# A change to a kernel

A Trainium2 kernel in Tile for eight cores. Each change is traced through the code before it is run; then its result is given, and at the end why.

## The inputs

From the reference program:

~~~python
kernel_name = 'mk_xattn_ffn_d1_seqx_r4_a4951e'
~~~

The reference program's inputs, by name, type and shape, before any split over the cores:

~~~text
x: bfloat16 [32, 112, 512]
ctx_512: bfloat16 [32, 375, 128]
L0_xattn_Wq: bfloat16 [512, 512]
L0_xattn_Wkv_expand: bfloat16 [1024, 128]
L0_xattn_Wout: bfloat16 [512, 512]
L0_ffn_gate_w: bfloat16 [8, 512]
L0_ffn_expert_fc1: bfloat16 [8, 352, 512]
L0_ffn_expert_fc2: bfloat16 [8, 352, 512]
L0_ffn_expert_proj: bfloat16 [8, 512, 352]
L0_ffn_shared_fc1: bfloat16 [1408, 512]
L0_ffn_shared_fc2: bfloat16 [1408, 512]
L0_ffn_shared_proj: bfloat16 [512, 1408]
L0_ffn_shared_gate_w: bfloat16 [1, 512]
~~~

## The kernel

This version passes the check below.

~~~python
import contextlib
import math
import concourse.bass as bass
from concourse import mybir
from concourse.libnrt import PhysicalAddress, get_dma_mask_from_physical, logical_to_physical_core_id
BF = mybir.dt.bfloat16
F32 = mybir.dt.float32
U32 = mybir.dt.uint32
ACT = mybir.ActivationFunctionType
ALU = mybir.AluOpType
AX = mybir.AxisListType
CAP = 160
FULL = 448
REST = 96
NB = 4
S = 112
D8 = ("core_a", "core_b", "hbm")
def input_shard_spec():
    return {
        "x": (D8, None, None),
        "ctx_512": (D8, None, None),
        "L0_ffn_expert_fc1": (D8, None, None),
        "L0_ffn_expert_fc2": (D8, None, None),
        "L0_ffn_expert_proj": (None, D8, None),
        "L0_ffn_shared_fc1": (D8, None),
        "L0_ffn_shared_fc2": (D8, None),
        "L0_ffn_shared_proj": (D8, None),
    }
def kernel(tc, ins, outs):
    nc = tc.nc
    x, ctx = ins["x"], ins["ctx_512"]
    Wq, Wkv, Wout = ins["L0_xattn_Wq"], ins["L0_xattn_Wkv_expand"], ins["L0_xattn_Wout"]
    gw, sgw = ins["L0_ffn_gate_w"], ins["L0_ffn_shared_gate_w"]
    ef1, ef2, ep = ins["L0_ffn_expert_fc1"], ins["L0_ffn_expert_fc2"], ins["L0_ffn_expert_proj"]
    sf1, sf2, sp = ins["L0_ffn_shared_fc1"], ins["L0_ffn_shared_fc2"], ins["L0_ffn_shared_proj"]
    out = outs[0]
    xs_d = nc.dram_tensor("xs_d", [8 * FULL, 512], BF)
    o_d = nc.dram_tensor("o_d", [8 * FULL, 512], BF)
    cnt = [0]
    def evac(o, i):
        cnt[0] += 1
        if cnt[0] % 2:
            nc.scalar.copy(o, i)
        else:
            nc.vector.tensor_copy(o, i)
    with (
        tc.sbuf_pool(name="const", bufs=1) as cp,
        tc.sbuf_pool(name="wts", bufs=1) as wp,
        tc.psum_pool(name="ps", bufs=8) as pp,
        contextlib.ExitStack() as stack,
    ):
        def mmtile(shape, dt=F32):
            return pp.tile(shape, dt, name="mm", tag="mm", bufs=8)
        evA = wp.tile([128, 8, 2, 4, 176], BF, name="evA")
        evB = wp.tile([128, 8, 2, 4, 352], BF, name="evB")
        evC = wp.tile([128, 8, 4, 3, 2, 64], BF, name="evC")
        evD = wp.tile([128, 8, 11, 64], BF, name="evD")
        evL = wp.tile([128, 2, 4, 3, 128], BF, name="evL")
        ident = cp.tile([128, 128], BF, name="ident")
        ones = cp.tile([128, 128], BF, name="ones")
        triu = cp.tile([S, S], BF, name="triu")
        iota8 = cp.tile([S, 8], F32, name="iota8")
        iotaE = cp.tile([S, 8], F32, name="iotaE")
        xsb = cp.tile([S, NB, 512], BF, name="xsb")
        gwT = cp.tile([128, 4, 9], BF, name="gwT")
        oh = cp.tile([S, NB, 2, 8], F32, name="oh")
        msel = cp.tile([S, NB, 8], BF, name="msel")
        top = cp.tile([S, NB, 8], F32, name="top")
        tix = cp.tile([S, NB, 8], U32, name="tix")
        lg = cp.tile([S, NB, 9], F32, name="lg")
        rowE = cp.tile([1, 8], BF, name="rowE")
        jk = cp.tile([S, NB, 2, 8], F32, name="jk")
        exw = cp.tile([S, NB, 8], F32, name="exw")
        es = cp.tile([S, NB, 1], F32, name="es")
        wts = cp.tile([S, NB, 2], F32, name="wts")
        sig = cp.tile([S, NB, 1], F32, name="sig")
        slot = cp.tile([S, NB, 2], U32, name="slot")
        last = cp.tile([REST, 8], F32, name="last")
        most = cp.tile([1, 1], F32, name="most")
        mostu = cp.tile([1, 1], U32, name="mostu")
        mnD = cp.tile([128, 11, 64], BF, name="mnD")
        halfc = cp.tile([S, 2], F32, name="halfc")
        nc.vector.memset(halfc[:], -0.5)
        ecst = cp.tile([S, 1, 1], F32, name="ecst")
        nc.vector.memset(ecst[:], math.e)
        nc.scalar.preload_act_table_set("natural_log_exp_and_others")
        def rstd_of(stat_in, n, pool, tag, bufs=1):
            st = pool.tile([S, n, 6], F32, name="st" + tag, bufs=bufs)
            mv = pool.tile([S, n, 2], F32, name="mv" + tag, bufs=bufs)
            rs = pool.tile([S, n, 1], F32, name="rs" + tag, bufs=bufs)
            for i in range(n):
                nc.vector.bn_stats(st[:, i, :], stat_in[i])
                nc.vector.bn_aggr(mv[:, i, :], st[:, i, :])
            nc.gpsimd.tensor_scalar_add(rs[:], mv[:, :, 1:2], 1e-5)
            nc.gpsimd.tensor_tensor(rs[:, :, 0], rs[:, :, 0], halfc[:, 0:n], ALU.pow)
            return mv, rs
        if True:
            stack2 = stack.enter_context(contextlib.ExitStack())
            ap = stack2.enter_context(tc.sbuf_pool(name="attn", bufs=1))
            ctxT = ap.tile([128, FULL], BF, name="ctxT")
            wkT = ap.tile([128, 1024], BF, name="wkT")
            woT = ap.tile([128, 4, 512], BF, name="woT")
            qT = ap.tile([128, 4, FULL], BF, name="qT")
            kT = ap.tile([128, 4, FULL], BF, name="kT")
            vv = ap.tile([S, NB, 16, 32], BF, name="vv")
            E = ap.tile([128, 16, S], BF, name="E")
            mask4 = ap.tile([S, 1, S], BF, name="mask4")
            Mt = [ap.tile([S, 128], BF, name="Mt%d" % b) for b in range(NB)]
            mp = stack.enter_context(tc.sbuf_pool(name="mid", bufs=1, side="right", reuse_waits="tile"))
            wq2 = mp.tile([128, 2, 4, 512], BF, name="wq2", tag="tx")
            xnT = mp.tile([128, 4, FULL], BF, name="xnT", tag="txn")
            rawB = mp.tile([88, 2, 4, 512], BF, name="rawB", tag="ths", padded_shape=[128, 2, 4, 616])
            wor = mp.tile([128, 4, 512], BF, name="wor", tag="two")
            sp_ = stack2.enter_context(tc.sbuf_pool(name="start", bufs=1))
            stack.enter_context(tc.manual_schedule())
            def raw(shape, name):
                return sp_.tile(shape, BF, name=name)
            wqr, wqT = wq2[:, 0], wq2[:, 1]
            ctxr = raw([S, NB, 128], "ctxr")
            wkr = raw([128, 8, 128], "wkr")
            xns = [sp_.tile([S, 512], BF, name="xn", tag="xn", bufs=4) for b in range(NB)]
            rawA = raw([88, 2, 2, 512], "rawA")
            mnA = raw([128, 2, 4, 176], "mnA")
            gr = sp_.tile([S, 512], BF, name="gr", tag="xn", bufs=4)
            rawC = raw([128, 4, 352], "rawC")
            rawD = raw([128, 4, 128], "rawD")
            rawE = raw([64, 8, 48], "rawE")
            rawF = raw([64, 3, 8, 16], "rawF")
            mnB = raw([128, 2, 4, 352], "mnB")
            mnC = raw([128, 4, 3, 2, 64], "mnC")
            xv = x[:, :, :].rearrange("b p c -> p b c")
            wqv = Wq[:, :].rearrange("(k p) c -> p k c", p=128)
            nc.sync.dma_start(out=xsb[:, 0:2], in_=xv[:, 0:2])
            nc.scalar.dma_start(out=wkr[:], in_=Wkv[:, :].rearrange("(k p) c -> p k c", p=128))
            nc.sync.dma_start(out=ctxr[:], in_=ctx[:, 0:S, :].rearrange("b p c -> p b c"))
            nc.scalar.dma_start(out=wqr[:, :, 0:256], in_=wqv[:, :, 0:256])
            nc.sync.dma_start(out=xsb[:, 2:4], in_=xv[:, 2:4])
            nc.scalar.dma_start(out=wqr[:, :, 256:512], in_=wqv[:, :, 256:512])
            nc.sync.dma_start(out=rawA[:, 0], in_=sf1[:, :].rearrange("(k p) c -> p k c", p=88))
            nc.sync.dma_start(out=rawA[:, 1], in_=sf2[:, :].rearrange("(k p) c -> p k c", p=88))
            for f, wsrc in enumerate((ef1, ef2)):
                nc.sync.dma_start(out=rawB[:, f], in_=wsrc[0, :, :].rearrange("(k p) c -> p k c", p=88))
            nc.sync.dma_start(out=wor[:], in_=Wout[:, :].rearrange("(k p) c -> p k c", p=128))
            for e2 in range(2):
                nc.sync.dma_start(out=rawC[64 * e2:64 * e2 + 64],
                                  in_=ep[:, :, :].rearrange("(a t) c f -> t c a f", t=2)[e2])
            spv = sp[:, :].rearrange("c (r f) -> c r f", r=8)
            nc.sync.dma_start(out=rawD[0:64], in_=spv[:, 0:4, 0:128])
            nc.sync.dma_start(out=rawD[64:128], in_=spv[:, 4:8, 0:128])
            nc.sync.dma_start(out=rawE[:], in_=spv[:, :, 128:176])
            nc.sync.dma_start(out=gr[0:8, :], in_=gw[:, :])
            nc.sync.dma_start(out=gr[8:9, :], in_=sgw[:, :])
            nc.vector.memset(ones[:], 1.0)
            nc.gpsimd.affine_select(out=ident[:], in_=ones[:], pattern=[[-1, 128]], compare_op=ALU.is_equal,
                                    fill=0.0, base=0, channel_multiplier=1)
            wt = mmtile([128, 512])
            for _ in range(32):
                nc.tensor.matmul(wt[:, 0:128], ones[:], ones[:], start=True, stop=True)
            nc.vector.memset(mnD[:], 0.0)
            nc.vector.memset(mask4[:], 0.0)
            nc.vector.memset(E[:], 0.0)
            nc.gpsimd.affine_select(out=mask4[:], in_=mask4[:], pattern=[[0, 1], [-1, S]], compare_op=ALU.is_ge,
                                    fill=-1e30, base=0, channel_multiplier=1)
            cc_block = contextlib.ExitStack()
            cc = cc_block.enter_context(tc.collective(replica_groups=[list(range(8))],
                                                      shared_outs=[evA[:], evB[:], evC[:], evD[:]], sems=4))
            def send(i, ev, o, m):
                cc.remote_dma_broadcast_einops(o, m, remote_sem=cc.sems[i], repeat="R p f -> S p R f")
                cc.wait_inc(cc.sems[i], 16, acquire=[ev[:]])
            def xn_n(p, mv, rs):
                for i in range(2):
                    b = 2 * p + i
                    nc.vector.tensor_scalar(xns[b][:], xsb[:, b, :], mv[:, i, 0:1], rs[:, i, :], ALU.subtract, ALU.mult)
            ln1 = rstd_of([xsb[:, 0, :], xsb[:, 1, :]], 2, sp_, "1_0")
            xn_n(0, *ln1)
            ln1 = rstd_of([xsb[:, 2, :], xsb[:, 3, :]], 2, sp_, "1_1")
            for b in range(NB):
                nc.gpsimd.tensor_copy(Mt[b][:, 0:S], mask4[:, 0, :])
            nc.gpsimd.affine_select(out=E[:], in_=E[:], pattern=[[0, 16], [-1, S]], compare_op=ALU.not_equal,
                                    fill=1.0, base=0, channel_multiplier=1)
            nc.gpsimd.affine_select(out=E[:], in_=E[:], pattern=[[-1, 16], [0, S]], compare_op=ALU.not_equal,
                                    fill=1.0, base=-S, channel_multiplier=1)
            def tr_half(src, dst, h, copy):
                t = mmtile([128, 1024], BF)
                for c2 in range(2):
                    cc_ = h * 2 + c2
                    for k in range(4):
                        o = c2 * 512 + k * 128
                        nc.tensor.transpose(t[:, o:o + 128], src[:, k, cc_ * 128:cc_ * 128 + 128], ident[:])
                copy(dst[:, 2 * h:2 * h + 2, :].rearrange("p a b -> p (a b)"), t[:])
            t = mmtile([128, 1024], BF)
            for k in range(8):
                nc.tensor.transpose(t[:, k * 128:k * 128 + 128], wkr[:, k, :], ident[:])
            nc.scalar.copy(wkT[:], t[:])
            t = mmtile([128, 1024], BF)
            for b in range(NB):
                nc.tensor.transpose(t[:, b * S:b * S + S], ctxr[:, b, :], ident[0:S, 0:S])
            nc.scalar.copy(ctxT[:], t[:, 0:448])
            tr_half(wqr, wqT, 0, nc.scalar.copy)
            tr_half(wqr, wqT, 1, nc.scalar.copy)
            for g in range(4):
                t = mmtile([128, 512])
                nc.tensor.matmul(t[:, 0:448], wkT[:, g * 128:g * 128 + 128], ctxT[:], start=True, stop=True)
                nc.vector.tensor_copy(kT[:, g, :], t[:, 0:448])
                if g == 1:
                    xn_n(1, *ln1)
            def xn_t(b):
                t = mmtile([128, 1024], BF)
                for c in range(4):
                    nc.tensor.transpose(t[:, c * S:c * S + S], xns[b][:, c * 128:c * 128 + 128], ident[0:S, 0:S])
                nc.scalar.copy(xnT[:, :, b * S:(b + 1) * S], t[:, 0:448].rearrange("p (a q) -> p a q", a=4))
            xn_t(0)
            xn_t(1)
            tA = []
            for f in range(2):
                t = mmtile([128, 1024], BF)
                for c in range(4):
                    for k in range(2):
                        o = c * 176 + k * 88
                        nc.tensor.transpose(t[:, o:o + 88], rawA[:, f, k, c * 128:c * 128 + 128], ident[0:88, 0:88])
                tA.append(t)
            def q_half(h):
                th = slice(224 * h, 224 * h + 224)
                for g2 in range(2):
                    t = mmtile([128, 512])
                    for g in range(2):
                        for c in range(4):
                            nc.tensor.matmul(t[:, 224 * g:224 * g + 224], wqT[:, c, (2 * g2 + g) * 128:(2 * g2 + g) * 128 + 128], xnT[:, c, th],
                                             start=c == 0, stop=c == 3, skip_group_check=True)
                    nc.scalar.mul(qT[:, 2 * g2:2 * g2 + 2, th], t[:, 0:448].rearrange("p (g q) -> p g q", g=2), 1.0 / (32.0 ** 0.5))
            q_half(0)
            nc.scalar.copy(mnA[:, 0].rearrange("p a b -> p (a b)"), tA[0][:, 0:704])
            nc.vector.tensor_copy(mnA[:, 1].rearrange("p a b -> p (a b)"), tA[1][:, 0:704])
            send(0, evA, evA[:].rearrange("p r a b c -> p r (a b c)"), mnA[:].rearrange("p a b c -> p (a b c)"))
            xn_t(2)
            xn_t(3)
            def fill_v(b):
                t = mmtile([S, 512])
                nc.tensor.matmul(t[:], ctxT[:, b * S:b * S + S], wkT[:, 512:1024], start=True, stop=True)
                nc.scalar.copy(vv[:, b].rearrange("p h d -> p (h d)"), t[:])
            nc.gpsimd.affine_select(out=triu[:], in_=ones[0:S, 0:S], pattern=[[1, S]], compare_op=ALU.is_gt,
                                    fill=0.0, base=0, channel_multiplier=-1)
            nc.gpsimd.iota(iota8[:], [[1, 8]], base=0, channel_multiplier=0, allow_small_or_imprecise_dtypes=True)
            nc.gpsimd.iota(iotaE[:], [[FULL, 8]], base=0, channel_multiplier=0, allow_small_or_imprecise_dtypes=True)
            nc.gpsimd.tensor_copy(rowE[:], iotaE[0:1, :])
            nc.gpsimd.tensor_copy(rawF[:].rearrange("p l r i -> p r l i"), rawE[:].rearrange("p r (l i) -> p r l i", l=3))
            for k in range(2):
                nc.sync.dma_start(
                    out=xs_d[:, :].rearrange("(e r) c -> e r c", e=8)[:, 80 * k:80 * k + 80, :].rearrange("e p c -> p e c"),
                    in_=mnD[0:80].rearrange("p a b -> p (a b)")[:, 0:512].rearrange("p (o c) -> p o c", o=1).to_broadcast([80, 8, 512]))
            def fill_b(f, h):
                def go():
                    t = mmtile([128, 1024], BF)
                    for c2 in range(2):
                        c = h * 2 + c2
                        for k in range(4):
                            o = c2 * 352 + k * 88
                            nc.tensor.transpose(t[:, o:o + 88], rawB[:, f, k, c * 128:c * 128 + 128], ident[0:88, 0:88])
                    nc.scalar.copy(mnB[:, f, 2 * h:2 * h + 2, :].rearrange("p a b -> p (a b)"), t[:, 0:704])
                    if f == 1 and h == 1:
                        send(1, evB, evB[:].rearrange("p r a b c -> p r (a b c)"), mnB[:].rearrange("p a b c -> p (a b c)"))
                return go
            def fill_c(h):
                def go():
                    t = mmtile([128, 1024], BF)
                    for a2_ in range(2):
                        a = h * 2 + a2_
                        for ch in range(3):
                            o = a2_ * 384 + ch * 128
                            b0 = (0, 128, 224)[ch]
                            nc.tensor.transpose(t[:, o:o + 128], rawC[:, a, b0:b0 + 128], ident[:])
                    (nc.scalar.copy if h else nc.vector.tensor_copy)(mnC[:, 2 * h:2 * h + 2].rearrange("p a b c d -> p (a b c d)"), t[:, 0:768])
                    if h == 1:
                        nc.scalar.mul(mnC[0:32, 2 * h:2 * h + 2, 2, :, :], mnC[0:32, 2 * h:2 * h + 2, 2, :, :], 0.0)
                    else:
                        nc.vector.memset(mnC[0:32, 2 * h:2 * h + 2, 2, :, :], 0.0)
                    if h == 1:
                        send(2, evC, evC[:].rearrange("p r a b c d -> p r (a b c d)"), mnC[:].rearrange("p a b c d -> p (a b c d)"))
                return go
            def fill_d():
                t = mmtile([128, 1024], BF)
                for j in range(4):
                    nc.tensor.transpose(t[:, j * 128:j * 128 + 128], rawD[:, j, :], ident[:])
                for l in range(3):
                    nc.tensor.transpose(t[:, 512 + l * 64:576 + l * 64], rawF[:, l].rearrange("p r i -> p (r i)"), ident[0:64, 0:64])
                tv = t[:, 0:512].rearrange("p (j h c) -> p j h c", j=4, h=2)
                nc.scalar.copy(mnD[:, 0:4, :], tv[:, :, 0, :])
                nc.scalar.copy(mnD[:, 4:8, :], tv[:, :, 1, :])
                nc.scalar.copy(mnD[:, 8:11, :], t[:, 512:704].rearrange("p (l c) -> p l c", l=3))
            def fill_g():
                t = mmtile([128, 1024], BF)
                for c in range(4):
                    nc.tensor.transpose(t[:, c * 16:c * 16 + 9], gr[0:9, c * 128:c * 128 + 128], ident[0:9, 0:9])
                nc.scalar.copy(gwT[:], t[:, 0:64].rearrange("p (c n) -> p c n", c=4)[:, :, 0:9])
            fills = [fill_b(0, 0), fill_b(0, 1), fill_b(1, 0), fill_b(1, 1),
                     lambda: tr_half(wor, woT, 0, nc.scalar.copy), lambda: tr_half(wor, woT, 1, nc.vector.tensor_copy),
                     fill_c(0), fill_c(1), fill_g, fill_d]
            def fill():
                if fills:
                    fills.pop(0)()
            a2 = stack2.enter_context(tc.sbuf_pool(name="att2", bufs=2))
            MTs, PTs, AOs, AOTs, nrm = {}, {}, {}, {}, {}
            def toks(b):
                return slice(b * S, (b + 1) * S)
            def st_a(b):
                for t2 in range(2):
                    sps = [mmtile([S, 512]) for jj in range(2)]
                    for jj in range(2):
                        nc.tensor.matmul(sps[jj][:, 0:448], ident[0:S, 0:S], mask4[:].to_broadcast([S, 4, S]),
                                         start=True, stop=False, skip_group_check=True)
                    for g in range(4):
                        for jj in range(2):
                            r = slice(32 * (2 * t2 + jj), 32 * (2 * t2 + jj) + 32)
                            nc.tensor.matmul(sps[jj][:, g * S:g * S + S], qT[r, g, toks(b)], kT[r, g, toks(b)],
                                             start=False, stop=g == 3, skip_group_check=True)
                    for jj in range(2):
                        c0 = S + 8 * t2 + 4 * jj
                        nc.vector.tensor_reduce(
                            out=Mt[b][:, c0:c0 + 4],
                            in_=sps[jj][:, 0:448].rearrange("p (g k) -> p g k", g=4),
                            axis=AX.X, op=ALU.max, negate=True)
            def st_bt(b):
                t = mmtile([128, 1024], BF)
                nc.tensor.transpose(t[:, 0:S], Mt[b][:], ident[0:S, 0:S])
                MTs[b] = a2.tile([128, S], BF, name="MT", bufs=3)
                nc.scalar.copy(MTs[b][:], t[:, 0:S])
            def st_be(b):
                PT = PTs[b] = a2.tile([S, 16, S], BF, name="PT", bufs=2)
                for t2 in range(2):
                    sps = [mmtile([S, 512]) for jj in range(2)]
                    for jj in range(2):
                        for g in range(4):
                            h = (2 * t2 + jj) * 4 + g
                            nc.tensor.matmul(sps[jj][:, g * S:g * S + S], E[:, h, :], MTs[b][:],
                                             start=g == 0, stop=False, skip_group_check=True)
                    for g in range(4):
                        for jj in range(2):
                            r = slice(32 * (2 * t2 + jj), 32 * (2 * t2 + jj) + 32)
                            nc.tensor.matmul(sps[jj][:, g * S:g * S + S], kT[r, g, toks(b)], qT[r, g, toks(b)],
                                             start=False, stop=g == 3, skip_group_check=True)
                    for jj in range(2):
                        j = 2 * t2 + jj
                        nc.scalar.activation(PT[:, 4 * j:4 * j + 4, :].rearrange("p g q -> p (g q)"),
                                             sps[jj][:, 0:448], ACT.Exp)
            def st_c(b):
                o_, d_ = mmtile([128, 4, S]), mmtile([128, 4, S])
                for w, dst in ((None, d_), (vv, o_)):
                    for g in range(4):
                        for j in range(4):
                            nc.tensor.matmul(dst[32 * j:32 * j + 32, g, :],
                                             ones[0:S, 0:32] if w is None else w[:, b, 4 * g + j, :],
                                             PTs[b][:, 4 * j + g, :], start=True, stop=True, skip_group_check=True)
                rc = a2.tile([128, 4, S], F32, name="rc", bufs=2)
                nc.scalar.activation(rc[:], d_[:], ACT.Ln)
                nc.scalar.activation(rc[:], rc[:], ACT.Exp, scale=-1.0)
                AOTs[b] = (o_, rc)
            def st_cm(b):
                o_, rc = AOTs[b]
                AOTs[b] = a2.tile([128, 4, S], BF, name="AOT", bufs=3)
                nc.vector.tensor_tensor(AOTs[b][:], o_[:], rc[:], ALU.mult)
            def st_dw(b):
                t = mmtile([S, 512])
                for g in range(4):
                    nc.tensor.matmul(t[:], AOTs[b][:, g, :], woT[:, g, :], start=g == 0, stop=g == 3)
                nrm[b] = t
            def st_dx(b):
                nc.vector.tensor_tensor(x2[:, b, :], nrm[b][:], xsb[:, b, :], ALU.add)
                mv, rs = rstd_of([x2[:, b, :]], 1, a2, "2_%d" % b, 1)
                nrm[b] = (mv, rs)
            def st_dn(b):
                mv, rs = nrm[b]
                nc.vector.tensor_scalar(xn2s[b], x2[:, b, :], mv[:, 0, 0:1], rs[:, 0, :], ALU.subtract, ALU.mult)
            def st_et(b):
                t = mmtile([128, 1024], BF)
                for c in range(4):
                    nc.tensor.transpose(t[:, c * S:c * S + S], xn2s[b][:, c * 128:c * 128 + 128], ident[0:S, 0:S])
                nc.scalar.copy(xn2T[:, :, toks(b)], t[:, 0:448].rearrange("p (a q) -> p a q", a=4))
            def st_er(b):
                t = mmtile([S, 512])
                for c in range(4):
                    nc.tensor.matmul(t[:, 0:9], xn2T[:, c, toks(b)], gwT[:, c, :], start=c == 0, stop=c == 3)
                nc.vector.max(top[:, b, :], t[:, 0:8])
                nc.vector.max_index(tix[:, b, :], top[:, b, :], t[:, 0:8])
                nc.scalar.copy(lg[:, b, :], t[:, 0:9])
                nc.vector.tensor_tensor(oh[:, b], tix[:, b, 0:2].rearrange("p (k o) -> p k o", o=1).to_broadcast([S, 2, 8]),
                                        iota8[:].rearrange("p (o e) -> p o e", o=1).to_broadcast([S, 2, 8]), ALU.is_equal)
                nc.vector.tensor_tensor(msel[:, b, :], oh[:, b, 0, :], oh[:, b, 1, :], ALU.add)
            scat = []
            ranks = {}
            def route_p(b):
                t = ranks[b] = mmtile([S, 512])
                nc.tensor.matmul(t[:, 0:8], ones[0:1, 0:S], rowE[:], start=True, stop=False)
                for bb in range(b + 1):
                    nc.tensor.matmul(t[:, 0:8], triu[:] if bb == b else ones[0:S, 0:S], msel[:, bb, :], start=False, stop=bb == b)
            def route_v(b):
                nc.vector.tensor_tensor(jk[:, b], oh[:, b], ranks[b][:, 0:8].rearrange("p (o e) -> p o e", o=1).to_broadcast([S, 2, 8]), ALU.mult)
                with nc.allow_low_precision(reason="a whole number below 4096 and seven zeros"):
                    nc.vector.tensor_reduce(out=slot[:, b, :], in_=jk[:, b], axis=AX.X, op=ALU.add)
            def route_s(b):
                for k in range(2):
                    ins_ = nc.gpsimd.indirect_dma_start(out=xs_d[:, :], out_offset=bass.IndirectOffsetOnAxis(ap=slot[:, b, k:k + 1], axis=0),
                                                        in_=xn2s[b], in_offset=None)
                    ins_ = getattr(ins_, "ins", ins_)
                    for o_ in scat:
                        tc.declare_no_dep(ins_, o_, reason="the scatters write distinct rows")
                    scat.append(ins_)
            def count():
                t = mmtile([128, 512])
                for b in range(NB):
                    nc.tensor.matmul(t[:, 0:8], ones[0:S, :], msel[:, b, :], start=b == 0, stop=b == NB - 1)
                nc.vector.tensor_reduce(out=most[:], in_=t[0:1, 0:8], axis=AX.X, op=ALU.max)
                nc.vector.tensor_copy(mostu[:], most[:])
                nc.vector.tensor_scalar(last[:], t[0:REST, 0:8], 1.0, 0.0, ALU.subtract, ALU.max)
            def left_fc():
                for f in range(2):
                    for c in range(4):
                        nc.gpsimd.tensor_copy(evL[:, f, c].rearrange("p l (r i) -> p r l i", r=8),
                                              evA[:, :, f, c, 128:176].rearrange("p r (l i) -> p r l i", l=3))
            def shared_fc(pool, j, th):
                n = th.stop - th.start
                ts = [mmtile([128, 512]) for f in range(2)]
                for f in range(2):
                    for c in range(4):
                        nc.tensor.matmul(ts[f][:, 0:n], evA[:, j, f, c, 0:128] if j < 8 else evL[:, f, c, j - 8, :], xn2T[:, c, th],
                                         start=c == 0, stop=c == 3)
                sl = pool.tile([128, 224], BF, name="sl", bufs=2)
                nc.scalar.activation(sl[:, 0:n], ts[0][:, 0:n], ACT.Silu)
                nc.vector.tensor_tensor(hs[:, j, th], ts[1][:, 0:n], sl[:, 0:n], ALU.mult)
            H0, H1, Q2, Q3 = slice(0, 224), slice(224, 448), slice(224, 336), slice(336, 448)
            def S0(n=1):
                for _ in range(n):
                    shared_fc(a2, *sh.pop(0))
            sh = [(j, H0) for j in range(11)] + [(0, H1), (1, H1)] + [(j, Q2) for j in range(2, 11)] + [(j, Q3) for j in range(2, 11)]
            st_a(0); fill(); st_a(1); q_half(1); fill_v(0); fill(); st_bt(0); fill(); fill_v(1); st_a(2); st_be(0); st_bt(1); fill_v(2); fill(); left_fc(); st_a(3); st_be(1)
            st_c(0); st_bt(2); fill(); fill_v(3); st_cm(0); st_be(2); fill(); st_c(1); st_bt(3); st_cm(1)
            x2 = mp.tile([S, NB, 512], F32, name="x2", tag="tx")
            xn2T = mp.tile([128, 4, FULL], BF, name="xn2T", tag="txn")
            hs = mp.tile([128, 11, FULL], BF, name="hs", tag="ths")
            xn2a = mp.tile([128, 4, 512], BF, name="xn2a", tag="two")
            xn2s = [xn2a[0:S, b, :] for b in range(NB)]
            st_dw(0); st_dx(0); fill(); st_be(3); fill(); st_dw(1); fill(); st_dn(0); st_dx(1); st_et(0); st_c(2); st_cm(2); st_c(3); st_er(0); st_cm(3); st_dn(1); fill()
            st_dw(2); route_p(0); st_et(1); st_dw(3); route_v(0); st_dx(2); st_er(1); route_s(0); st_dn(2); st_dx(3)
            while fills:
                fill()
            S0(); route_p(1); route_v(1); st_et(2); S0(); st_er(2); route_s(1); st_dn(3); S0(); route_p(2); st_et(3); route_v(2); route_s(2); S0(); st_er(3); S0(2); route_p(3); route_v(3); route_s(3); count()
            nc.vector.tensor_tensor(exw[:], top[:], top[:, :, 0:1].to_broadcast([S, NB, 8]), ALU.subtract)
            S0(9)
            stack2.close()
            fp = stack.enter_context(tc.sbuf_pool(name="ffn", bufs=2, reuse_waits="tile"))
            xs_v = xs_d[:, :].rearrange("(e r) c -> e r c", e=8)
            o_v = o_d[:, :].rearrange("(e r) c -> e r c", e=8)
            xg = [fp.tile([128, 4, 512], BF, name="xg%d" % i, bufs=1) for i in range(2)]
            xl = [fp.tile([128, 512], BF, name="xl%d" % i, bufs=1) for i in range(2)]
            for i in range(2):
                nc.sync.dma_start(out=xg[i][:], in_=xs_v[4 * i:4 * i + 4, 0:128, :].rearrange("e p c -> p e c"))
                for e in range(4):
                    nc.sync.dma_start(out=xl[i][32 * e:32 * e + 32, :], in_=xs_v[4 * i + e, 128:CAP, :])
            most_r = nc.values_load(mostu[0:1, 0:1], min_val=0, max_val=FULL,
                                    skip_runtime_bounds_check_because="a count of at most 448 tokens")
            with tc.If(most_r > CAP):
                with tc.sbuf_pool(name="rest", bufs=2) as rp:
                    row = rp.tile([REST, 3], F32, name="row", bufs=1)
                    idf = rp.tile([REST, 8, 3], F32, name="idf", bufs=1)
                    idu = rp.tile([REST, 8, 3], U32, name="idu", bufs=1)
                    nc.gpsimd.iota(row[:], [[REST, 3]], base=CAP, channel_multiplier=1, allow_small_or_imprecise_dtypes=True)
                    nc.vector.tensor_tensor(idf[:], last[:].rearrange("p (e o) -> p e o", o=1).to_broadcast([REST, 8, 3]),
                                            row[:].rearrange("p (o r) -> p o r", o=1).to_broadcast([REST, 8, 3]), ALU.min)
                    nc.vector.tensor_tensor(idf[:], idf[:], iotaE[0:REST].rearrange("p (e o) -> p e o", o=1).to_broadcast([REST, 8, 3]), ALU.add)
                    nc.vector.tensor_copy(idu[:], idf[:])
                    with tc.For_i(0, 4) as a:
                        with tc.For_i(0, 2) as e2:
                            e = a * 2 + e2
                            idx = rp.tile([REST, 3], U32, name="idx")
                            nc.vector.tensor_copy(idx[:], idu[:, bass.ds(e, 1), :].rearrange("p e r -> p (e r)"))
                            xT = rp.tile([128, 4, 3 * REST], BF, name="xT")
                            for r in range(3):
                                xr = rp.tile([REST, 512], BF, name="xr")
                                nc.gpsimd.indirect_dma_start(out=xr[:], out_offset=None, in_=xs_d[:, :],
                                                             in_offset=bass.IndirectOffsetOnAxis(ap=idx[:, r:r + 1], axis=0))
                                t = mmtile([128, 1024], BF)
                                for c in range(4):
                                    nc.tensor.transpose(t[:, c * REST:c * REST + REST], xr[:, c * 128:c * 128 + 128], ident[0:REST, 0:REST])
                                nc.vector.tensor_copy(xT[:, :, r * REST:r * REST + REST],
                                                      t[:, 0:4 * REST].rearrange("p (a b) -> p a b", a=4))
                            hr = rp.tile([128, 3, 3 * REST], BF, name="hr")
                            for ch in range(3):
                                b0 = (0, 128, 224)[ch]
                                ts = [mmtile([128, 512]) for f in range(2)]
                                for f in range(2):
                                    for c in range(4):
                                        nc.tensor.matmul(ts[f][:, 0:3 * REST],
                                                         evB[:, bass.ds(e, 1), f, c, b0:b0 + 128].rearrange("p e f -> p (e f)"),
                                                         xT[:, c, :], start=c == 0, stop=c == 3)
                                sr = rp.tile([128, 3 * REST], BF, name="sr")
                                nc.scalar.activation(sr[:], ts[0][:, 0:3 * REST], ACT.Silu)
                                nc.vector.tensor_tensor(hr[:, ch, :], ts[1][:, 0:3 * REST], sr[:], ALU.mult)
                            for r in range(3):
                                t = mmtile([128, 512])
                                for ch in range(3):
                                    nc.tensor.matmul(t[0:REST, :], hr[:, ch, r * REST:r * REST + REST],
                                                     evC[:, :, bass.ds(a, 1), ch, bass.ds(e2, 1), :].rearrange("p r a t c -> p (r a t) c"),
                                                     start=ch == 0, stop=ch == 2)
                                orr = rp.tile([REST, 512], BF, name="orr")
                                nc.scalar.copy(orr[:], t[0:REST, :])
                                nc.sync.dma_start(out=o_d[bass.ds(e * FULL + (CAP + REST * r), REST), :], in_=orr[:])
            xlTs, xes, hes = {}, {}, {}
            def ex_l(i):
                xlTs[i] = fp.tile([128, 4, 128], BF, name="xlT")
                t = mmtile([128, 1024], BF)
                for c in range(4):
                    nc.tensor.transpose(t[:, c * 128:c * 128 + 128], xl[i][:, c * 128:c * 128 + 128], ident[:])
                nc.vector.tensor_copy(xlTs[i][:].rearrange("p a b -> p (a b)"), t[:, 0:512])
            def ex_x(e):
                t = mmtile([128, 1024], BF)
                for c in range(4):
                    nc.tensor.transpose(t[:, c * 128:c * 128 + 128], xg[e // 4][:, e % 4, c * 128:c * 128 + 128], ident[:])
                xe = xes[e] = fp.tile([128, 4, CAP], BF, name="xe", bufs=3)
                nc.vector.tensor_copy(xe[:, :, 0:128], t[:, 0:512].rearrange("p (a b) -> p a b", a=4))
                nc.gpsimd.tensor_copy(xe[:, :, 128:CAP], xlTs[e // 4][:, :, 32 * (e % 4):32 * (e % 4) + 32])
            def ex_f(e):
                ts = [mmtile([128, 512]) for f in range(2)]
                for f in range(2):
                    for ch in range(3):
                        b0 = (0, 128, 224)[ch]
                        for c in range(4):
                            nc.tensor.matmul(ts[f][:, ch * CAP:ch * CAP + CAP], evB[:, e, f, c, b0:b0 + 128], xes[e][:, c, :],
                                             start=c == 0, stop=c == 3, skip_group_check=True)
                sl = fp.tile([128, 3 * CAP], BF, name="sle")
                he = hes[e] = fp.tile([128, 3, CAP], BF, name="he", bufs=8)
                nc.scalar.activation(sl[:], ts[0][:, 0:3 * CAP], ACT.Silu)
                nc.vector.tensor_tensor(he[:].rearrange("p a b -> p (a b)"), ts[1][:, 0:3 * CAP], sl[:], ALU.mult)
            def ex_g(e):
                t = mmtile([128, 512])
                for ch in range(3):
                    nc.tensor.matmul(t[:], hes[e][:, ch, 0:128], evC[:, :, e // 2, ch, e % 2, :], start=ch == 0, stop=ch == 2)
                og = fp.tile([128, 512], BF, name="og", bufs=6)
                nc.scalar.copy(og[:], t[:])
                nc.sync.dma_start(out=o_d[e * FULL:e * FULL + 128, :], in_=og[:])
            def ex_gl(i):
                t = mmtile([128, 512])
                for ch in range(3):
                    for e4 in range(4):
                        e = 4 * i + e4
                        nc.tensor.matmul(t[32 * e4:32 * e4 + 32, :], hes[e][:, ch, 128:CAP], evC[:, :, e // 2, ch, e % 2, :],
                                         start=ch == 0, stop=ch == 2, skip_group_check=True)
                og = fp.tile([128, 512], BF, name="ogl")
                nc.vector.tensor_copy(og[:], t[:])
                for e4 in range(4):
                    nc.sync.dma_start(out=o_v[4 * i + e4, 128:CAP, :], in_=og[32 * e4:32 * e4 + 32, :])
            ex_l(0); ex_x(0); ex_x(1); ex_f(0); ex_x(2)
            send(3, evD, evD[:].rearrange("p r a b -> p r (a b)"), mnD[:].rearrange("p a b -> p (a b)"))
            cc_block.close()
            ex_f(1); ex_g(0); ex_x(3); ex_f(2); ex_g(1)
            ex_l(1); ex_x(4); ex_f(3); ex_g(2); ex_x(5); ex_f(4); ex_g(3); ex_gl(0)
            ex_x(6); ex_f(5); ex_g(4); ex_x(7); ex_f(6); ex_g(5); ex_f(7); ex_g(6); ex_gl(1); ex_g(7)
            nc.gpsimd.tensor_tensor(exw[:], ecst[:].to_broadcast([S, NB, 8]), exw[:], ALU.pow)
            nc.scalar.activation(sig[:], lg[:, :, 8:9], ACT.Tanh, scale=0.5)
            nc.vector.tensor_scalar(sig[:], sig[:], 0.5, 0.5, ALU.mult, ALU.add)
            nc.vector.tensor_reduce(out=es[:], in_=exw[:], axis=AX.X, op=ALU.add)
            nc.vector.reciprocal(es[:], es[:])
            nc.vector.tensor_tensor(wts[:], exw[:, :, 0:2], es[:].to_broadcast([S, NB, 2]), ALU.mult)
            evBf = evB[:].rearrange("p r a b c -> p (r a b c)")
            evO = [evBf[0:S, b * 4096:(b + 1) * 4096].rearrange("p (r c) -> p r c", r=8) for b in range(NB)]
            yo = fp.tile([S, NB, 512], BF, name="yo", bufs=1)
            ov = out[:, :, :].rearrange("(r b) p c -> b p r c", b=NB)
            pieces = [(0, 0, 512), (1, 0, 512), (2, 0, 512), (3, 0, 256), (3, 256, 256)]
            with tc.collective(replica_groups=[list(range(8))], shared_outs=[evB[:]], sems=len(pieces)) as cc:
                gts = [[fp.tile([S, 512], BF, name="gt%d" % k, bufs=4) for k in range(2)] for b in range(NB)]
                def gather(b):
                    for k in range(2):
                        nc.gpsimd.indirect_dma_start(out=gts[b][k][:], out_offset=None, in_=o_d[:, :],
                                                     in_offset=bass.IndirectOffsetOnAxis(ap=slot[:, b, k:k + 1], axis=0))
                def proj(b, c0=0, n=512):
                    t = mmtile([S, 512])
                    for j in range(11):
                        nc.tensor.matmul(t[:, 0:n], hs[:, j, toks(b)], evD[:, c0 // 64:(c0 + n) // 64, j, :], start=j == 0, stop=j == 10)
                    return t
                def add_k(b, k):
                    nc.vector.scalar_tensor_tensor(x2[:, b, :], gts[b][k][:], wts[:, b, k:k + 1], x2[:, b, :], ALU.mult, ALU.add)
                def final(b, t, c0=0, n=512):
                    nc.vector.scalar_tensor_tensor(yo[:, b, c0:c0 + n], t[:, 0:n], sig[:, b, :], x2[:, b, c0:c0 + n], ALU.mult, ALU.add)
                def S1(n):
                    for _ in range(n):
                        if sh:
                            shared_fc(fp, *sh.pop(0))
                def to_rank0(lo, hi):
                    for arm in tc.SwitchCoreId([mybir.EngineType.Pool, mybir.EngineType.SP], n=128):
                        rank = arm.logical % 8
                        phys = [logical_to_physical_core_id(arm.logical - rank + r, 0) for r in range(8)]
                        masks = [get_dma_mask_from_physical(phys[r], phys[0]) for r in range(8)]
                        if rank == 0:
                            if lo == 0:
                                cc.wait_entry_barrier(synchronizes=[evB[:]])
                            for i in range(lo, hi):
                                b, c0, n = pieces[i]
                                cs = slice(c0, c0 + n)
                                nc.sync.dma_start(out=ov[b][:, 0, cs], in_=yo[:, b, cs])
                                cc.wait_inc(cc.sems[i], sum(m.bit_count() for m in masks[1:]), acquire=[evO[b][:, :, cs]])
                                nc.sync.dma_start(out=ov[b][:, 1:8, cs], in_=evO[b][:, 1:8, cs])
                        else:
                            pa = PhysicalAddress.from_phys(phys[0], node_id=arm.node_id_4)
                            for i in range(lo, hi):
                                b, c0, n = pieces[i]
                                cs = slice(c0, c0 + n)
                                cc.remote_dma(evO[b][:, rank, cs], yo[:, b, cs], remote_sem=cc.sems[i], pid=pa.pnc,
                                              routing_id=pa.rid, dma_engine_mask=masks[rank])
                while sh and sh[0][1] != Q3:
                    S1(1)
                for b in range(3):
                    gather(b)
                ts_ = [proj(b) for b in range(3)]
                for b in range(2):
                    add_k(b, 0)
                    add_k(b, 1)
                    final(b, ts_[b])
                to_rank0(0, 2)
                gather(3)
                S1(1)
                add_k(2, 0)
                add_k(2, 1)
                final(2, ts_[2])
                S1(5)
                add_k(3, 0)
                S1(2)
                add_k(3, 1)
                S1(2)
                for b, c0, n in pieces[3:]:
                    final(b, proj(b, c0, n), c0, n)
                to_rank0(2, 5)
~~~

## The check

Each version is built for the chip and then run in the instruction-level simulator with its race detector on. The run must end, and the outputs must be finite and agree with the reference within bounds. A version can fail by a data race, a semaphore race, a deadlock, NaN or inf, wrong values, a read of memory that it has not written, or a refusal by the build. The simulator fills memory that was never written with NaN and refuses most reads of bytes that still belong to an earlier tile. Tile gives a tile its slot at its first write; tiles of one tag take their slots in the order in which the code first writes them, while other ready work may be reordered; a deadlock over slots is found when the kernel is built.

## Change 1, to the kernel above

~~~diff
--- before.py
+++ after.py
@@ -416,7 +416,7 @@
                     for c in range(4):
                         nc.gpsimd.tensor_copy(evL[:, f, c].rearrange("p l (r i) -> p r l i", r=8),
                                               evA[:, :, f, c, 128:176].rearrange("p r (l i) -> p r l i", l=3))
-            def shared_fc(pool, j, th):
+            def shared_fc(pool, j, th, later=False):
                 n = th.stop - th.start
                 ts = [mmtile([128, 512]) for f in range(2)]
                 for f in range(2):
@@ -425,12 +425,16 @@
                                          start=c == 0, stop=c == 3)
                 sl = pool.tile([128, 224], BF, name="sl", bufs=2)
                 nc.scalar.activation(sl[:, 0:n], ts[0][:, 0:n], ACT.Silu)
-                nc.vector.tensor_tensor(hs[:, j, th], ts[1][:, 0:n], sl[:, 0:n], ALU.mult)
+                def last():
+                    nc.vector.tensor_tensor(hs[:, j, th], ts[1][:, 0:n], sl[:, 0:n], ALU.mult)
+                if later:
+                    return last
+                last()
             H0, H1, Q2, Q3 = slice(0, 224), slice(224, 448), slice(224, 336), slice(336, 448)
             def S0(n=1):
                 for _ in range(n):
                     shared_fc(a2, *sh.pop(0))
-            sh = [(j, H0) for j in range(11)] + [(0, H1), (1, H1)] + [(j, Q2) for j in range(2, 11)] + [(j, Q3) for j in range(2, 11)]
+            sh = [(j, H0) for j in range(11)] + [(j, H1) for j in range(4)] + [(j, th) for th in (Q2, Q3) for j in range(4, 11)]
             st_a(0); fill(); st_a(1); q_half(1); fill_v(0); fill(); st_bt(0); fill(); fill_v(1); st_a(2); st_be(0); st_bt(1); fill_v(2); fill(); left_fc(); st_a(3); st_be(1)
             st_c(0); st_bt(2); fill(); fill_v(3); st_cm(0); st_be(2); fill(); st_c(1); st_bt(3); st_cm(1)
             x2 = mp.tile([S, NB, 512], F32, name="x2", tag="tx")
@@ -438,13 +442,13 @@
             hs = mp.tile([128, 11, FULL], BF, name="hs", tag="ths")
             xn2a = mp.tile([128, 4, 512], BF, name="xn2a", tag="two")
             xn2s = [xn2a[0:S, b, :] for b in range(NB)]
-            st_dw(0); st_dx(0); fill(); st_be(3); fill(); st_dw(1); fill(); st_dn(0); st_dx(1); st_et(0); st_c(2); st_cm(2); st_c(3); st_er(0); st_cm(3); st_dn(1); fill()
-            st_dw(2); route_p(0); st_et(1); st_dw(3); route_v(0); st_dx(2); st_er(1); route_s(0); st_dn(2); st_dx(3)
+            st_dw(0); st_dx(0); fill(); st_be(3); fill(); st_dw(1); fill(); st_dn(0); st_dx(1); st_et(0); st_c(2); st_cm(2); st_c(3); st_er(0); s_first = shared_fc(a2, *sh.pop(0), later=True); st_cm(3); st_dn(1)
+            st_dw(2); route_p(0); st_et(1); st_dw(3); route_v(0); st_dx(2); s_first(); st_er(1); route_s(0); st_dn(2); st_dx(3)
             while fills:
                 fill()
-            S0(); route_p(1); route_v(1); st_et(2); S0(); st_er(2); route_s(1); st_dn(3); S0(); route_p(2); st_et(3); route_v(2); route_s(2); S0(); st_er(3); S0(2); route_p(3); route_v(3); route_s(3); count()
+            S0(); route_p(1); route_v(1); S0(); st_et(2); S0(); st_er(2); route_s(1); st_dn(3); S0(2); route_p(2); st_et(3); route_v(2); route_s(2); S0(); st_er(3); S0(2); route_p(3); route_v(3); route_s(3); count()
             nc.vector.tensor_tensor(exw[:], top[:], top[:, :, 0:1].to_broadcast([S, NB, 8]), ALU.subtract)
-            S0(9)
+            S0(8)
             stack2.close()
             fp = stack.enter_context(tc.sbuf_pool(name="ffn", bufs=2, reuse_waits="tile"))
             xs_v = xs_d[:, :].rearrange("(e r) c -> e r c", e=8)
@@ -615,15 +619,15 @@
                     final(b, ts_[b])
                 to_rank0(0, 2)
                 gather(3)
-                S1(1)
                 add_k(2, 0)
                 add_k(2, 1)
                 final(2, ts_[2])
-                S1(5)
-                add_k(3, 0)
-                S1(2)
-                add_k(3, 1)
-                S1(2)
+                S1(4)
+                for k in range(2):
+                    part = fp.tile([S, 512], F32, name="part")
+                    nc.scalar.mul(part[:], gts[3][k][:], wts[:, 3, k:k + 1])
+                    nc.gpsimd.tensor_tensor(x2[:, 3, :], x2[:, 3, :], part[:], ALU.add)
+                S1(11)
                 for b, c0, n in pieces[3:]:
                     final(b, proj(b, c0, n), c0, n)
                 to_rank0(2, 5)
~~~

### Trace

**1. The diff, hunk by hunk.**
- `shared_fc` gains `later`. The vector multiply into `hs[:, j, th]` becomes a closure `last`, returned or called. It touches two `mm` PSUM slots and tag `sl`.
- `sh` is regrouped: 11 items with H0, 4 with H1, 7 with Q2, 7 with Q3.
- The attention tail drops a `fill()` after `st_dn(1)`, issues `s_first = shared_fc(a2, *sh.pop(0), later=True)` after `st_er(0)`, and calls `s_first()` after `st_dx(2)`.
- The `S0` calls are redistributed, and `S0(9)` becomes `S0(8)`.
- In the last collective, `add_k(3, k)` becomes `nc.scalar.mul` into a new tile `part`, then a GpSimd add into `x2[:, 3, :]`. The `S1` counts change.

**2. The closure.** `last` inside `shared_fc` is a local name. `count()` uses the outer tile `last[:]`, which is a different scope. The closure captures `ts`, `sl`, `j`, `th` and `n` of its own call, so later calls do not disturb it.

**3. The `sh` list and coverage.** The length is 11+4+14 = 29. Row j has H0 for all 11, then H1 for j 0..3, then Q2 and Q3 for j 4..10, so every `hs` row covers columns 0:448. `s_first` pops one item. The S0 calls before `count()` are 1, 1, 1, 2, 1, 2 = 8, reaching (8, H0). `S0(8)` takes (9, H0), (10, H0), four H1 and two Q2. Left are 5 Q2 and 7 Q3. The `while sh and sh[0][1] != Q3` loop takes 5, `S1(4)` takes 4, and `S1(11)` takes the last 3 and stops on `if sh`. All are done before `proj(3, ...)`.

The H1 items run after `st_et(3)`, so their tokens exist.

**4. PSUM slots around `s_first`.** Could holding `ts[1]` until `s_first()` jam the eight `mm` slots? The order of tiles is: c(2) two, c(3) two, er(0), ts0, ts1, dw(2), route_p(0), et(1), dw(3), er(1).
- `route_p(0)` takes the slot of eight tiles earlier, which is c(2)'s `o_`. It is released by `st_cm(2)`, already issued.
- `dw(3)` takes that of c(3)'s first or second tile. `st_cm(3)` is issued before it.
- `ts[1]` would be needed again only eight tiles later, after `s_first()`.

No cycle arises here. The `sl` slot has two buffers, and the first `S0()` takes the second one.

**5. What the moved matmul reads.** The item popped is (0, H0), with `H0 = slice(0, 224)`. The matmuls are

`nc.tensor.matmul(ts[f][:, 0:n], evA[:, j, f, c, 0:128] ..., xn2T[:, c, th], ...)`

For every c in 0..3 the moving operand is columns 0..223 of `xn2T`. With S = 112, these are the tokens of block 0 (0:112) and block 1 (112:224).

Who writes them? The only writer is `nc.scalar.copy(xn2T[:, :, toks(b)], ...)` in `st_et(b)`, where `toks(1)` is `slice(112, 224)`.

The issue order of the changed lines is `st_et(0); st_c(2); st_cm(2); st_c(3); st_er(0); s_first = shared_fc(...); st_cm(3); st_dn(1)`, and then on the next line `st_dw(2); route_p(0); st_et(1)`. So `st_et(1)` is written after the `s_first` matmuls, and even `st_dn(1)`, which produces `xn2s[1]`, comes after them.

**6. Does anything else supply columns 112:224?** Could a dependency make the matmul wait for `st_et(1)`? Tile derives dependencies from accesses in the order the code writes them. A read traced before a write makes the write wait for the read, not the reverse. `stack.enter_context(tc.manual_schedule())` is in force for this section, and no manual edge is declared here. Deferring `last` moves only the vector multiply; the eight matmuls and the Silu stay at the early place.

Does the slot hold older data? `xn2T` is tag `"txn"` in pool `mid` with `bufs=1`, the slot of `xnT`. Its first write is `st_et(0)`, columns 0:112 of each of four groups. Bytes 224..447 of each 896-byte group still hold the old `xnT` values of block 1, which is another tile. The matmul with `f=0, c=0` therefore reads 112 columns that `xn2T` has never had written. This happens on every schedule.

**7. The other uses of H0.** The following `S0()` comes after the `while fills` line, with `st_et(0)` and `st_et(1)` both issued, so (1, H0) and later are properly fed. The fault is confined to item (0, H0).

**8. The `evA` and `evL` operands.** For j = 0 the stationary operand is `evA[:, 0, f, c, 0:128]`, received under `cc.wait_inc(cc.sems[0], 16, acquire=[ev[:]])`. `left_fc()` already reads `evA` earlier, so this placement adds no new arrival question.

**9. The removed `fill()`.** Remaining entries run in `while fills: fill()`. Six fills run in the two `st_a`/`st_c` lines, and three more in the tail before the drop, so only `fill_d` remains. `fill_g` (the ninth) is called after `st_dw(1)`, ahead of `st_er(0)`, so `gwT` is present. `mnD` is sent only later.

**10. The `part` tiles.** `gts[3][k]` is bf16 in SBUF and `wts[:, 3, k:k + 1]` is a [112, 1] fp32 SBUF scale; the Trainium skill, on the ScalarE activation page, allows a per-partition pointer scale. The GpSimd add takes `x2` and `part`, both SBUF, so no PSUM rule is hit. Each tile is 2048 bytes per partition, two buffers, 4096 more.

Space in bytes: `wts` pool 109568, `mid` 25728, const about 7650, `ffn` 8192+2048+2048+3840+1920+7680+6144+2048+4096+8192+896+4096 = 51200, `rest` about 13500. The total is about 207650, against about 208 KiB. It fits, allowing for small padding.

The two adds on `x2[:, 3, :]` precede `final(3, ...)` in traced order, so tile dependencies cover the cross-engine hand-over.

**11. Weighing.** Slots, counts and space hold. The certain fault is in step 5: the early (0, H0) matmul reads `xn2T` columns 112:224 before `st_et(1)` writes them, while those bytes still belong to `xnT`. The forecast is a refused read of unwritten or foreign data. If those bytes were instead let through, row 0 of `hs` would be wrong for block 1.

Verdict before the run: it reads memory that it has not written, or goes out of bounds (chance of passing: 3 in 100).

### Result

The version read memory that it had not written, or went out of bounds.

~~~text
concourse.bass_interp.WorkerFailure: Worker process crashed during simulation: 1 (exit code 1), 2 (exit code 1), 3 (exit code 1), 4 (exit code 1), 5 (exit code 1), 6 (exit code 1), 7 (exit code 1), 8 (exit code 1)
Worker 1 raised RuntimeError: Attempt to read data for sbuf tensor xn2T_828 (id: 85) accessed memory that's potentially conflicting with
- xnT_155 (line 111, id: 49)
(The other workers' errors are in this exception's `raised`, and on stderr.)
~~~

## Trying a fix

Step 5 found it: the message's read of `xn2T_828` overlapping `xnT_155` is the early (0, H0) matmul reaching columns 112:224 before `st_et(1)` writes them. A repair must issue `s_first` after `st_et(1)`; placing it behind `st_dw(3)` keeps its deferred multiply.

~~~diff
--- before.py
+++ after.py
@@ -443,6 +443,6 @@
             xn2a = mp.tile([128, 4, 512], BF, name="xn2a", tag="two")
             xn2s = [xn2a[0:S, b, :] for b in range(NB)]
-            st_dw(0); st_dx(0); fill(); st_be(3); fill(); st_dw(1); fill(); st_dn(0); st_dx(1); st_et(0); st_c(2); st_cm(2); st_c(3); st_er(0); s_first = shared_fc(a2, *sh.pop(0), later=True); st_cm(3); st_dn(1)
-            st_dw(2); route_p(0); st_et(1); st_dw(3); route_v(0); st_dx(2); s_first(); st_er(1); route_s(0); st_dn(2); st_dx(3)
+            st_dw(0); st_dx(0); fill(); st_be(3); fill(); st_dw(1); fill(); st_dn(0); st_dx(1); st_et(0); st_c(2); st_cm(2); st_c(3); st_er(0); st_cm(3); st_dn(1)
+            st_dw(2); route_p(0); st_et(1); st_dw(3); s_first = shared_fc(a2, *sh.pop(0), later=True); route_v(0); st_dx(2); s_first(); st_er(1); route_s(0); st_dn(2); st_dx(3)
             while fills:
                 fill()
~~~

Both halves of H0 are now written before the eight matmuls read them. The eight-slot order becomes `dw(2)`, `route_p(0)`, `et(1)`, `dw(3)`, `ts[0]`, `ts[1]`, `er(1)`; the last four follow c(2)'s and c(3)'s tiles, whose readers are already issued, so no cycle arises. The `sh` order and SBUF sizes stay the same. The remaining risk is a fault in the last collective's new `part` path that the early crash hid. Chance of passing: 88 in 100.

The patched version passed the check.

The pass confirms that the refused read is gone; the patched version was not run on a chip. The patch cures the fault and keeps the deferred multiply. "A repair must issue `s_first` after `st_et(1)`" is too strong: an early item cut to tokens 0 to 111, with the rest of row 0 issued later, would mend it too. Given up is the early start beside `st_cm(3)`, `st_dn(1)` and `st_dw(2)`.

## Why change 1 failed

Tile makes a read wait for writes traced before it, not for later ones, and the checker refuses most reads of bytes that still belong to an earlier tile of the tag, this matmul's read among them. The passing kernel called its first `S0()` only after `st_et(1)`, which protected these lines.

On a chip (not run) the matmuls would take old `xnT` values, so `hs[:, 0, 112:224]` would be wrong.

The trace in hindsight. The forecast was right, by the right cause. Steps 5 and 6 decided it.

Step 4 has one false detail: "c(2)'s `o_`. It is released by `st_cm(2)`". The loop `((None, d_), (vv, o_))` writes `d_` first, so eight first writes before `route_p(0)` stands `d_`, released by the Ln in `st_c(2)`; its finding of no cycle stands.

The 29 items and the fill counts recount correctly. The patched version's pass settles for this check the doubts on `part` and the space, since those lines remain in it. The slot order around `s_first` in change 1 itself built without a deadlock, since its run reached the simulator.

To carry over. When a consumer is moved earlier among calls that fill one tile by column blocks, check the full column range it reads against the blocks already written at its new place, and which tile held that tag's slot before.
